# A change to a kernel

A Trainium2 kernel in raw Bass. Each change is traced through the code before it is run; then its result is given, and at the end why.

## The inputs

From the reference program:

~~~python
kernel_name = 'mk_xattn_seq_d4_seqx_r4_5dce55'
~~~

The reference program's inputs, by name, type and shape:

~~~text
x: float32 [2, 1024, 288]
ctx_1152: float32 [2, 154, 288]
mask_BxSxS2_ff0: float32 [2, 1024, 154]
L0_xattn_ln1_g: float32 [288]
L0_xattn_ln1_b: float32 [288]
L0_xattn_wq1: float32 [288, 288]
L0_xattn_bq1: float32 [288]
L0_xattn_wk1: float32 [288, 288]
L0_xattn_bk1: float32 [288]
L0_xattn_wv1: float32 [288, 288]
L0_xattn_bv1: float32 [288]
L0_xattn_wo1: float32 [288, 288]
L0_xattn_bo1: float32 [288]
L0_xattn_ln2_g: float32 [288]
L0_xattn_ln2_b: float32 [288]
L0_xattn_wq2: float32 [288, 288]
L0_xattn_bq2: float32 [288]
L0_xattn_wk2: float32 [288, 288]
L0_xattn_bk2: float32 [288]
L0_xattn_wv2: float32 [288, 288]
L0_xattn_bv2: float32 [288]
L0_xattn_wo2: float32 [288, 288]
L0_xattn_bo2: float32 [288]
L0_xattn_ln3_g: float32 [288]
L0_xattn_ln3_b: float32 [288]
L0_xattn_wfc1: float32 [1152, 288]
L0_xattn_bfc1: float32 [1152]
L0_xattn_wfc2: float32 [288, 1152]
L0_xattn_bfc2: float32 [288]
L1_xattn_ln1_g: float32 [288]
L1_xattn_ln1_b: float32 [288]
L1_xattn_wq1: float32 [288, 288]
L1_xattn_bq1: float32 [288]
L1_xattn_wk1: float32 [288, 288]
L1_xattn_bk1: float32 [288]
L1_xattn_wv1: float32 [288, 288]
L1_xattn_bv1: float32 [288]
L1_xattn_wo1: float32 [288, 288]
L1_xattn_bo1: float32 [288]
L1_xattn_ln2_g: float32 [288]
L1_xattn_ln2_b: float32 [288]
L1_xattn_wq2: float32 [288, 288]
L1_xattn_bq2: float32 [288]
L1_xattn_wk2: float32 [288, 288]
L1_xattn_bk2: float32 [288]
L1_xattn_wv2: float32 [288, 288]
L1_xattn_bv2: float32 [288]
L1_xattn_wo2: float32 [288, 288]
L1_xattn_bo2: float32 [288]
L1_xattn_ln3_g: float32 [288]
L1_xattn_ln3_b: float32 [288]
L1_xattn_wfc1: float32 [1152, 288]
L1_xattn_bfc1: float32 [1152]
L1_xattn_wfc2: float32 [288, 1152]
L1_xattn_bfc2: float32 [288]
L2_xattn_Wq: float32 [288, 288]
L2_xattn_Wk: float32 [288, 288]
L2_xattn_Wv: float32 [288, 288]
L2_xattn_Wo: float32 [288, 288]
L2_xattn_Wk_vip: float32 [288, 288]
L2_xattn_Wv_vip: float32 [288, 288]
L2_xattn_Wo_vip: float32 [288, 288]
L3_xattn_Wq: float32 [288, 288]
L3_xattn_Wk: float32 [288, 288]
L3_xattn_Wv: float32 [288, 288]
L3_xattn_Wo: float32 [288, 288]
L3_xattn_Wk_vip: float32 [288, 288]
L3_xattn_Wv_vip: float32 [288, 288]
L3_xattn_Wo_vip: float32 [288, 288]
~~~

## The kernel

This version passes the check below. Parts that the changes do not touch are left out, as marked.

~~~python
from contextlib import ExitStack
import concourse.bass as bass
from concourse import mybir
F32 = mybir.dt.float32
BF16 = mybir.dt.bfloat16
ALU = mybir.AluOpType
ACT = mybir.ActivationFunctionType
AX = mybir.AxisListType
P = 128
B, S, C = 2, 1024, 288
H, D = 16, 18
FF = 1152
S2 = 154
NVIP = 68
NT = S // P
KC = 96
CT = C // KC
FT = FF // KC
ZR = 9
KZ = KC + ZR
ZQ = 6
KQ = KC + ZQ
QKV = 3 * C
R1 = (QKV + 3 * C + FF) // KC
R2 = C // KC
O_WO, O_Q2, O_O2, O_F1, O_F2 = QKV, QKV + C, QKV + 2 * C, QKV + 3 * C, QKV + 3 * C + FF
OALL = O_F2 + C
MR = 4
SK = MR + 6 * D
VW = 32
MAGIC = 12582912.0
QSCALE = float(D) ** -0.5
def dims(ap, pattern, **sizes):
    return ap.rearrange(pattern, **sizes)
# ... lines 35 to 54 left out
class Stage:
    def __init__(self, name, sem):
        self.acc_ready = sem(f"{name}_acc_ready")
        self.acc_free = sem(f"{name}_acc_free")
        self.x_ready = sem(f"{name}_x_ready")
        self.hi_ready = sem(f"{name}_hi_ready")
        self.r_ready = sem(f"{name}_r_ready")
# ... lines 62 to 67 left out
        self.v_done = sem(f"{name}_v_done")
        self.in_ready = sem(f"{name}_in_ready")
        self.inT_ready = sem(f"{name}_inT_ready")
        self.inT_done = sem(f"{name}_inT_done")
def xattn_stack(nc, x, ctxT, mask, maskT, wrows, wfc2, bias, lng, lnb, wkvT, bkv, w23T, out, scratch):
    with ExitStack() as ctx:
        def sb(name, shape, dt=F32):
            return ctx.enter_context(nc.sbuf_tensor(name, shape, dt))
        def sem(name):
            return ctx.enter_context(nc.semaphore(name))
        xs = sb("xs", [P, B, NT, C])
        weights = sb("weights", [P, (CT * O_F2 + FT * C) // 2])
        w1T = dims(weights[:, 0:CT * O_F2 // 2].bitcast(BF16), "p (c o) -> p c o", c=CT)
# ... lines 81 to 123 left out
        RW = R1 + R2
# ... lines 125 to 134 left out
        MK = S2 // 2
# ... lines 136 to 148 left out
        FQ = (FF + ZR + 1) // 2
        ffq = [arena[:, o + j * FQ:o + (j + 1) * FQ].bitcast(BF16) for j in range(2)]
        o += 2 * FQ
        FP = FT * P // 2
        ffT = [dims(arena[:, o + j * FP:o + (j + 1) * FP].bitcast(BF16), "p (c n) -> p c n", c=FT) for j in range(2)]
        fin = [work[:, j * 2 * C:(j + 1) * 2 * C] for j in range(2)]
        finT = [work[0:KC, 4 * C + j * 6 * P:4 * C + (j + 1) * 6 * P] for j in range(2)]
        ps = ctx.enter_context(nc.psum_tensor("ps", [P, 8, 512], F32))
        def bank(n, parts=P):
            return ps[0:parts, n, :]
        def bank_bf(n, parts=P):
            return ps[0:parts, n, :].bitcast(BF16)
        def heads_of(ap, copies):
            return dims(ap, "p (h d) -> p h d", h=H).unsqueeze(2).to_broadcast([ap.shape[0], H, copies, D])
        def stack_q(j, slot, copies):
            v = stk[:, j % 3, 0, :, MR + slot * D:MR + (slot + copies) * D]
            return dims(v, "p h (r d) -> p h r d", r=copies)
        def stack_k(j, slot, copies, parts=P):
            v = stk[0:parts, j % 3, 1, :, MR:SK]
            v = dims(v, "p h (r d) -> p h r d", r=6)
            return v[:, :, slot:slot + 2 * copies - 1:2, :]
        def stack_psum(first, width=P):
            v = dims(ps[0:SK, first:first + 2, :].bitcast(BF16), "p a (h n) -> p (a h) n", h=H // 2)
            return v[:, :, 0:width]
# ... lines 173 to 211 left out
        kv = {k: {n: sem(f"{k}_{n}") for n in ("kv_begin", "kv_mm", "kv_stk", "kv_tr", "kv_done")}
              for k in ("cross", "vip")}
        st_qkv, st_q2, st_q3 = Stage("qkv", sem), Stage("q2", sem), Stage("q3", sem)
        st_out = Stage("out", sem)
        at_self = Attention("self", sem, [(t * P, P) for t in range(NT)], S, 1, 2)
# ... lines 217 to 220 left out
        def stand(engine, semaphore, value):
            engine.wait_ge(semaphore, value)
            engine.sem_inc(passed[engine.engine.name], 1)
        @block.sync
        def _(sp):
            for b in range(B):
                sp.dma_start(xs[:, b], x[b].rearrange("(t p) c -> p t c", p=P)).then_inc(x_loaded, 16)
            with sp.Fori(0, 2) as l:
                sp.wait_ge(prep_begin, l + 1)
# ... lines 230 to 254 left out
            for b in range(B):
                sp.dma_start(out[b].rearrange("(t p) c -> p t c", p=P), xs[:, b]).then_inc(stored, 16)
            sp.wait_ge(stored, 16 * B)
        @block.gpsimd
        def _(pool):
# ... lines 260 to 269 left out
            def rstd_of(m):
                pool.wait_ge(var_ready, m + 1)
                pool.tensor_tensor(rstd[:, :], vpe[:, :], mhalf[:, :], ALU.pow).then_inc(rstd_ready, 1)
            def add_bias(b, it, c, i, o0):
                stand(pool, scale_ready, it * 5 + c + 1)
                pool.tensor_tensor(xs[:, b], xs[:, b],
                                   bias_row[:, o0:o0 + C].unsqueeze(1).to_broadcast([P, NT, C]),
                                   ALU.add).then_inc(xb_done, 1)
            def head_values(at, src, it):
                def one(h, j, n, first):
                    stand(pool, at.ot_ready, n + 1 if first else n)
                    pool.tensor_copy(vhead[:, j, 0:src.shape[1], 0:D + 1], src[:, :, h, :]).then_inc(at.vh_ready, 1)
                one(0, 0, it * H, True)
                one(1, 1, it * H + 1, False)
                with pool.Fori(1, H // 2) as u_pair:
                    u = pool.snap(u_pair * 2)
                    for j in range(2):
                        one(u + j, j, pool.snap(it * H + u + j), False)
            with pool.Fori(0, 2) as l:
                with pool.Fori(0, B) as b:
# ... lines 290 to 293 left out
                    for t in range(NT):
                        pool.wait_ge(st_qkv.x_ready, g0 + t + 1)
                        pool.tensor_tensor(values[:, t, :, 0:D],
                                           dims(prod[:, t % 2, 2 * C:QKV], "p (h d) -> p h d", h=H),
                                           dims(bias_row[:, 2 * C:QKV], "p (h d) -> p h d", h=H),
                                           ALU.add).then_inc(st_qkv.v_done, 1)
                    pool.drain()
                    head_values(at_self, values, it)
# ... lines 302 to 313 left out
        def _(act):
            act.sem_inc(at_self.exp_done, 2)
            act.sem_inc(at_cross.exp_done, 2)
            act.sem_inc(at_vip.exp_done, 2)
            act.sem_inc(st_qkv.tk_free, 1)
            act.sem_inc(ft_free, 1)
            for s in (at_self, at_cross, at_vip):
                act.sem_inc(s.ot_ready, 1)
            act.wait_ge(consts_ready, 1)
            def scale_rows(n, src):
                act.wait_ge(scale_ready, n + 1)
                for t in range(NT):
                    act.activation(hbuf[:, t], src[:, t], ACT.Identity, bias=magic[:, 0:1],
                                   scale=rs[:, t:t + 1]).then_inc(y_ready, 1)
            def split_hi(st, j, g, keys):
                act.wait_ge(st.x_ready, g + 1)
                if not keys and j >= 3:
                    act.wait_ge(st.tq_ready, g - 2)
                ins = act.activation(stack_q(j, 0, 3), heads_of(prod[:, j % 2, 0:C], 3), ACT.Copy)
                if keys:
                    ins = act.activation(stack_k(j, 1, 3), heads_of(prod[:, j % 2, C:2 * C], 3), ACT.Copy)
                ins.then_inc(st.hi_ready, 1)
            def split_mid(st, j, g, keys):
                act.wait_ge(st.r_ready, g + 1)
                ins = act.activation(stack_q(j, 3, 2), heads_of(prod[:, j % 2, 0:C], 2), ACT.Copy)
                if keys:
                    ins = act.activation(stack_k(j, 2, 2), heads_of(prod[:, j % 2, C:2 * C], 2), ACT.Copy)
                ins.then_inc(st.mid_ready, 1)
            def attend(at, it):
                KT = at.KT
                def exp(n, j, kt):
                    k0, kn = at.key_tiles[kt]
                    slot = (j * KT + kt) % 4
                    act.wait_ge(at.scores_ready, n * KT + kt + 1)
                    act.wait_ge(at.pv_done, n * KT + kt + 1)
                    act.activation(probs[0:kn, slot, :], dims(ps[0:kn, 2 * (kt % 2):2 * (kt % 2) + 2, :], "p a n -> p (a n)"),
                                   ACT.Exp).then_inc(at.exp_done, 1)
                def copy_rows(h, n):
                    act.wait_ge(at.rows_ready, n + 1)
                    act.activation(qstk[0:at.rows, h, :], bank_bf(7, at.rows), ACT.Copy).then_inc(at.rows_done, 1)
                def copy_out(n):
                    w = 256 * at.groups
                    act.wait_ge(at.pv_done, n * KT + KT + 4)
                    act.activation(oT[:, 0:w], ps[:, 6, 0:w], ACT.Copy).then_inc(at.ot_ready, 1)
                def unit(h, n, j, more, before):
                    exp(n, j, 0)
                    if before:
                        copy_out(n - 1)
                    if more:
                        copy_rows(h + 1, n + 1)
                    for kt in range(1, KT):
                        exp(n, j, kt)
                copy_rows(0, it * H)
                unit(0, it * H, 0, True, False)
                unit(1, it * H + 1, 1, True, True)
                with act.Fori(1, H // 2 - 1) as u_pair:
                    u = act.snap(u_pair * 2)
                    for j in range(2):
                        unit(u + j, act.snap(it * H + u + j), j, True, True)
                unit(H - 2, it * H + H - 2, 0, True, True)
                unit(H - 1, it * H + H - 1, 1, False, True)
                copy_out(it * H + H - 1)
            with act.Fori(0, 2) as l:
                act.wait_ge(wscale_ready, l + 1)
                with act.Fori(0, R1 // 6) as r_six:
                    r = act.snap(r_six * 6)
                    for k in range(6):
                        act.activation(wst1[:, r + k], wst1[:, r + k], ACT.Identity, bias=magic[0:KC, 0:1],
                                       scale=wstat[0:KC, 3, bass.ds(r + k, 1)]).then_inc(wy_ready, 1)
                for r in range(R2):
                    act.activation(wst2[:, r], wst2[:, r], ACT.Identity, bias=magic[0:KC, 0:1],
                                   scale=wstat[0:KC, 3, R1 + r:R1 + r + 1]).then_inc(wy_ready, 1)
                with act.Fori(0, B) as b:
                    it = act.snap(l * B + b)
                    scale_rows(it * 5, hbuf)
                    g0 = act.snap(it * NT)
                    for step in range(NT + 3):
                        if 0 <= step - 1 < NT:
                            split_mid(st_qkv, step - 1, g0 + step - 1, True)
                        if step >= 3:
                            t = step - 3
                            act.wait_ge(st_qkv.tk_ready, g0 + t + 1)
                            act.activation(kstk[0:SK, :, t * P:(t + 1) * P], stack_psum(6), ACT.Copy)\
                                .then_inc(st_qkv.tk_free, 1)
                        if step < NT:
                            split_hi(st_qkv, step, g0 + step, True)
                    attend(at_self, it)
                    scale_rows(it * 5 + 1, attn)
                    scale_rows(it * 5 + 2, hbuf)
                    for step in range(NT + 1):
                        if step:
                            split_mid(st_q2, step - 1, g0 + step - 1, False)
                        if step < NT:
                            split_hi(st_q2, step, g0 + step, False)
                    attend(at_cross, it)
                    scale_rows(it * 5 + 3, attn)
                    scale_rows(it * 5 + 4, hbuf)
                    with act.Fori(0, NT // 2) as t_pair:
                        t = act.snap(t_pair * 2)
                        g = [act.snap(it * NT + t + j) for j in range(2)]
                        for j in range(2):
                            act.wait_ge(f_in, g[j] + 1)
                            act.activation(ff[j], ff[j], ACT.Gelu).then_inc(f_out, 1)
                        for j in range(2):
                            act.wait_ge(f_scale, g[j] + 1)
                            act.activation(ff[j], ff[j], ACT.Identity, bias=magic[:, 0:1],
                                           scale=rs2[:, j:j + 1]).then_inc(f_y, 1)
                        for j in range(2):
                            act.wait_ge(ft_ready, g[j] + 1)
                            act.activation(dims(ffT[j][0:KZ], "p c n -> p (c n)"),
                                           dims(ps[0:KZ, 6:8, :].bitcast(BF16), "p a n -> p (a n)")[:, 0:FT * P],
                                           ACT.Copy).then_inc(ft_free, 1)
            with act.Fori(0, 2) as l:
                with act.Fori(0, B) as b:
                    it = act.snap(l * B + b)
                    act.wait_ge(ctx_begin, it + 1)
                    g0 = act.snap(it * NT)
                    for step in range(NT + 2):
                        if step < NT:
                            if step >= 2:
                                act.wait_ge(st_q3.inT_ready, g0 + step - 1)
                            act.activation(fin[step % 2][:, 0:C], xs[:, b, step], ACT.Copy).then_inc(st_q3.in_ready, 1)
                        if step >= 2:
                            split_mid(st_q3, step - 2, g0 + step - 2, False)
                        if 1 <= step <= NT:
                            split_hi(st_q3, step - 1, g0 + step - 1, False)
                    attend(at_vip, it)
                    act.wait_ge(at_vip.a_done, it * H + H + 2)
                    with act.Fori(0, NT // 2) as t_pair:
                        t = act.snap(t_pair * 2)
                        g = [act.snap(it * NT + t + j) for j in range(2)]
                        for j in range(2):
                            act.wait_ge(st_out.inT_ready, g[j] + 1)
                            act.activation(fin[j][:, 0:C], attn[:, t + j], ACT.Copy)
                            act.activation(fin[j][:, C:2 * C], attn_vip[:, t + j], ACT.Copy)\
                                .then_inc(st_out.in_ready, 1)
        @block.tensor
        def _(pe):
            pe.wait_ge(ident_ready, 2)
            pe.wait_ge(consts_ready, 1)
            def transpose_q8(n):
                for t in range(NT):
                    pe.wait_ge(q8_tile, n * NT + t + 1)
                    for c in range(CT - 1):
                        k = 2 * (t % 4) + c
                        ins = pe.transpose(bank_bf(t // 4, KC)[:, k * P:(k + 1) * P],
                                           q8[:, t, c * KC:(c + 1) * KC], ident[:, :])
                    if t % 4 == 3:
                        ins.then_inc(q8t_psum, 1)
                pe.wait_ge(q8_ready, n + 1)
                for t in range(NT):
                    ins = pe.transpose(bank_bf(2, KQ)[:, t * P:(t + 1) * P], q8[:, t, (CT - 1) * KC:], ident[:, :])
                ins.then_inc(q8t_psum, 1)
            def linear(t, dst, o0, width):
                for c in range(CT):
                    k = KQ if c == CT - 1 else KC
                    ins = pe.matmul(dst, q8T[0:k, c, t, :], w1T[0:k, c, o0:o0 + width],
                                    start=(c == 0), stop=(c == CT - 1))
                return ins
            def transpose_stack(st, j, g, which, first, ready, free):
                pe.wait_ge(free, g + 1)
                for h in range(H):
                    ins = pe.transpose(stack_psum(first)[:, h], stk[:, j % 3, which, h, :], ident[:, :])
                ins.then_inc(ready, 1)
            def project_out(n, o0, idx):
                with pe.Fori(0, NT // 2) as t_pair:
                    t = pe.snap(t_pair * 2)
                    for j in range(2):
                        g = pe.snap(idx * NT + t + j)
                        pe.wait_ge(q8t_ready, n * 3 + 3)
                        pe.wait_ge(lin_free, g + 1)
                        linear(t + j, ps[:, 2 * j, 0:C], o0, C).then_inc(lin_ready, 1)
            def keys_values(kind, it, loaded, need, weights_of):
                s = kv[kind]
                at = at_cross if kind == "cross" else at_vip
                pe.wait_ge(loaded, need)
                pe.wait_ge(s["kv_begin"], it + 1)
                for kt, (k0, kn) in enumerate(at.key_tiles):
                    for which in range(2):
                        for c in range(CT):
                            ins = pe.matmul(ps[0:kn, 2 * kt + which, 0:C], ctxT_sb[:, c, k0:k0 + kn],
                                            weights_of(kt, which, c), start=(c == 0), stop=(c == CT - 1))
                    ins.then_inc(s["kv_mm"], 1)
                for kt, (k0, kn) in enumerate(at.key_tiles):
                    pe.wait_ge(s["kv_stk"], it * 2 + kt + 1)
                    for h in range(H):
                        ins = pe.transpose(stack_psum(4 + 2 * kt, kn)[:, h], stk[0:kn, kt, 1, h, :], ident[0:kn, 0:kn])
                    ins.then_inc(s["kv_tr"], 1)
            def attend(at, it, kk):
                KT, NP1 = at.KT, at.steps
                per = NP1 // KT
                def pass1(h, n, i):
                    pe.wait_ge(at.pass1_free, n * NP1 + i + 1)
                    if at.key_len == S:
                        t, half = i // 2, i % 2
                        ins = pe.matmul(bank(4 + i % 2), qstk[0:SK, h, t * P:(t + 1) * P],
                                        kk[0:SK, h, half * 512:(half + 1) * 512], start=True, stop=True)
                    else:
                        for k in range(2):
                            t = 2 * i + k
                            ins = pe.matmul(ps[:, 4 + i % 2, 256 * k:256 * k + S2], qstk[0:SK, h, t * P:(t + 1) * P],
                                            kk[0:SK, h, 0:S2], start=True, stop=True)
                    ins.then_inc(at.pass1_ready, 1)
                def rows(n, j):
                    pe.wait_ge(at.parts_ready, n + 1)
                    for t in range(NT):
                        ins = pe.transpose(bank_bf(7, at.rows)[:, t * P:(t + 1) * P],
                                           mparts[:, j, t, 0:at.rows], ident[:, :])
                    ins.then_inc(at.rows_ready, 1)
                def scores(h, n, kt):
                    k0, kn = at.key_tiles[kt]
                    pe.wait_ge(at.exp_done, n * KT + kt + 1)
                    for half in range(2):
                        dst = ps[0:kn, 2 * (kt % 2) + half, :]
                        masked_too = at is at_cross
                        ins = pe.matmul(dst, kk[0:SK, h, k0:k0 + kn], qstk[0:SK, h, half * 512:(half + 1) * 512],
                                        start=True, stop=not masked_too)
                        if masked_too:
                            for r in range(3):
# ... lines 533 to 535 left out
                def products(n, j, kt):
# ... lines 537 to 544 left out
                    for q in range(4):
                        ins = pe.matmul(ps[32 * q:32 * q + VW, 6, o0:o0 + S // 4],
                                        vhead[0:kn, j, kt, :], probs[0:kn, slot, q * S // 4:(q + 1) * S // 4],
                                        start=first, stop=(at.groups == 2 or kt == KT - 1), skip_group_check=True)
                    ins.then_inc(at.pv_done, 1)
                def turn_out(n):
                    pe.wait_ge(at.ot_ready, n + 2)
                    for k in range(2 * at.groups):
                        ins = pe.transpose(ps[:, 7, k * P:(k + 1) * P], oT[:, k * P:(k + 1) * P], identf[:, :])
                    ins.then_inc(at.otr_ready, 1)
# ... lines 555 to 567 left out
                            products(n - 1, 1 - j, KT - 1)
                        if kt == 0 and more:
                            pe.wait_ge(at.a_done, n + 1)
                            rows(n + 1, 1 - j)
                        if kt == min(2, KT - 1) and before:
                            if more:
                                pe.wait_ge(at.rows_done, n + 2)
                            else:
                                pe.wait_ge(at.a_done, n + 1)
                            turn_out(n - 1)
                n0 = pe.snap(it * H)
                for i in range(NP1):
                    pass1(0, n0, i)
                for i in range(NP1):
                    pass1(1, n0 + 1, i)
                pe.wait_ge(at.a_done, n0 + 2)
                rows(n0, 0)
                unit(0, n0, 0, True, True, False)
                unit(1, n0 + 1, 1, True, True, True)
                with pe.Fori(1, H // 2 - 1) as u_pair:
                    u = pe.snap(u_pair * 2)
                    for j in range(2):
                        unit(u + j, pe.snap(it * H + u + j), j, True, True, True)
                unit(H - 2, n0 + H - 2, 0, False, True, True)
                unit(H - 1, n0 + H - 1, 1, False, False, True)
                products(n0 + H - 1, 1, KT - 1)
                pe.wait_ge(at.a_done, n0 + H + 1)
                turn_out(n0 + H - 1)
            with pe.Fori(0, 2) as l:
                stand(pe, wscale_ready, l + 1)
                pe.transpose(ps[0:R1 + R2, 4, 0:KC], wstat[0:KC, 2, :], identf[0:KC, 0:KC]).then_inc(swt_psum, 1)
                stand(pe, qw_ready, 2 * l + 1)
                with pe.Fori(0, R1 // 2) as r_pair:
                    r = pe.snap(r_pair * 2)
                    for j in range(2):
                        pe.wait_ge(wt_free, l * R1 + r + j + 1)
                        for c in range(CT):
                            ins = pe.matmul(ps[0:KZ, j, c * KC:(c + 1) * KC], qw1[:, r + j, c * KC:c * KC + KZ],
                                            ident[0:KC, 0:KC], start=True, stop=True)
                        ins.then_inc(wt_ready, 1)
                stand(pe, qw_ready, 2 * l + 2)
                for r in range(R2):
                    pe.wait_ge(wt2_free, l * R2 + r + 1)
                    for c in range(FT):
                        ins = pe.matmul(ps[0:KZ, 5 + c // 4, (c % 4) * KC:(c % 4 + 1) * KC],
                                        qw2[:, r, c * KC:c * KC + KZ], ident[0:KC, 0:KC], start=True, stop=True)
                    ins.then_inc(wt2_ready, 1)
                with pe.Fori(0, B) as b:
                    it = pe.snap(l * B + b)
                    transpose_q8(it * 5)
                    g0 = pe.snap(it * NT)
                    pe.wait_ge(q8t_ready, it * 15 + 3)
                    for step in range(NT + 2):
                        if step < NT:
                            j = step % 2
                            pe.wait_ge(st_qkv.acc_free, g0 + step + 1)
                            linear(step, ps[:, 2 * j, 0:432], 0, 432)
                            linear(step, ps[:, 2 * j + 1, 0:432], 432, 432).then_inc(st_qkv.acc_ready, 1)
                        if step >= 2:
                            t = step - 2
                            pe.wait_ge(st_qkv.stk_ready, g0 + t + 1)
                            transpose_stack(st_qkv, t, g0 + t, 0, 4, st_qkv.tq_ready, st_qkv.tq_free)
                            transpose_stack(st_qkv, t, g0 + t, 1, 6, st_qkv.tk_ready, st_qkv.tk_free)
                    pe.wait_ge(st_qkv.tq_free, it * NT + NT + 1)
                    pe.wait_ge(st_qkv.tk_free, it * NT + NT + 1)
                    attend(at_self, it, kstk)
                    transpose_q8(it * 5 + 1)
                    project_out(it * 5 + 1, O_WO, it * 2)
                    keys_values("cross", it, cross_loaded, it * 80 + 80,
                                lambda kt, which, c: wkv[:, c, which * C:(which + 1) * C])
                    transpose_q8(it * 5 + 2)
                    pe.wait_ge(q8t_ready, (it * 5 + 2) * 3 + 3)
                    for step in range(NT + 2):
                        if step < NT:
                            pe.wait_ge(st_q2.acc_free, g0 + step + 1)
                            linear(step, ps[:, 2 * (step % 2), 0:C], O_Q2, C).then_inc(st_q2.acc_ready, 1)
                        if step >= 2:
                            t = step - 2
                            pe.wait_ge(st_q2.stk_ready, g0 + t + 1)
                            transpose_stack(st_q2, t, g0 + t, 0, 4 + 2 * (t % 2), st_q2.tq_ready, st_q2.tq_free)
                    pe.wait_ge(st_q2.tq_free, it * NT + NT + 2)
                    pe.wait_ge(kv["cross"]["kv_done"], it * 2 + 2)
                    pe.wait_ge(mask_parts, it + 1)
                    attend(at_cross, it, kstk2)
                    transpose_q8(it * 5 + 3)
                    project_out(it * 5 + 3, O_O2, it * 2 + 1)
                    transpose_q8(it * 5 + 4)
                    with pe.Fori(0, NT // 2) as t_pair:
                        t = pe.snap(t_pair * 2)
                        g = [pe.snap(it * NT + t + j) for j in range(2)]
                        pe.wait_ge(q8t_ready, (it * 5 + 4) * 3 + 3)
                        for j in range(2):
                            pe.wait_ge(f_free, g[j] + 1)
                            for k in range(3):
                                w = FF // 3
                                ins = linear(t + j, ps[:, 3 * j + k, 0:w], O_F1 + k * w, w)
                            ins.then_inc(f1_ready, 1)
                        for j in range(2):
                            pe.wait_ge(f_q, g[j] + 1)
                            pe.wait_ge(ft_free, g[j] + 1)
                            for c in range(FT):
                                ins = pe.transpose(bank_bf(6 + c // 8, KZ)[:, (c % 8) * P:(c % 8 + 1) * P],
                                                   ffq[j][:, c * KC:c * KC + KZ], ident[:, :])
                            ins.then_inc(ft_ready, 1)
                        for j in range(2):
                            pe.wait_ge(ft_free, g[j] + 2)
                            for c in range(FT):
                                k = KZ if c == FT - 1 else KC
                                ins = pe.matmul(ps[:, 3 * j, 0:C], ffT[j][0:k, c, :], w2T[0:k, c, :],
                                                start=(c == 0), stop=(c == FT - 1))
                            ins.then_inc(f2_ready, 1)
            with pe.Fori(0, 2) as l:
                with pe.Fori(0, B) as b:
                    it = pe.snap(l * B + b)
                    pe.wait_ge(w23_loaded, l * 16 + 16)
                    keys_values("vip", it, ctx_loaded, it * 16 + 16,
                                lambda kt, which, c: w23[0:KC, c, (3 + 2 * kt + which) * C:(4 + 2 * kt + which) * C])
                    g0 = pe.snap(it * NT)
                    for step in range(NT + 3):
                        if step < NT:
                            j = step % 2
                            pe.wait_ge(st_q3.in_ready, g0 + step + 1)
                            if step >= 2:
                                pe.wait_ge(st_q3.x_ready, g0 + step - 1)
                            for c in range(CT):
                                ins = pe.transpose(ps[0:KC, j, c * P:(c + 1) * P], fin[j][:, c * KC:(c + 1) * KC], identf[:, :])
                            ins.then_inc(st_q3.inT_ready, 1)
                        if 1 <= step <= NT:
                            j = (step - 1) % 2
                            pe.wait_ge(st_q3.inT_done, g0 + step)
                            for c in range(CT):
                                ins = pe.matmul(ps[:, 2 + j, 0:C], finT[j][:, c * P:(c + 1) * P], w23[0:KC, c, 0:C],
                                                start=(c == 0), stop=(c == CT - 1))
                            ins.then_inc(st_q3.acc_ready, 1)
                        if step >= 3:
                            t = step - 3
                            pe.wait_ge(st_q3.stk_ready, g0 + t + 1)
                            transpose_stack(st_q3, t, g0 + t, 0, 4 + 2 * (t % 2), st_q3.tq_ready, st_q3.tq_free)
                    pe.wait_ge(st_q3.tq_free, it * NT + NT + 2)
                    pe.wait_ge(kv["vip"]["kv_done"], it * 2 + 2)
                    attend(at_vip, it, kstk2)
                    with pe.Fori(0, NT // 2) as t_pair:
                        t = pe.snap(t_pair * 2)
                        g = [pe.snap(it * NT + t + j) for j in range(2)]
                        for j in range(2):
                            pe.wait_ge(st_out.in_ready, g[j] + 1)
                            pe.wait_ge(st_out.acc_free, g[j] + 1)
                            for c in range(2 * CT):
                                ins = pe.transpose(ps[0:KC, 2 * j + c // 4, (c % 4) * P:(c % 4 + 1) * P],
                                                   fin[j][:, c * KC:(c + 1) * KC], identf[:, :])
                            ins.then_inc(st_out.inT_ready, 1)
                        for j in range(2):
                            pe.wait_ge(st_out.inT_done, g[j] + 1)
                            for c in range(2 * CT):
                                o0 = C + (c // CT) * C
                                ins = pe.matmul(ps[:, 4 + j, 0:C], finT[j][:, c * P:(c + 1) * P],
                                                w23[0:KC, c % CT, o0:o0 + C], start=(c == 0), stop=(c == 2 * CT - 1))
                            ins.then_inc(st_out.acc_ready, 1)
        @block.vector
        def _(dve):
            for s in (at_self, at_cross, at_vip):
                dve.sem_inc(s.pass1_free, 2)
                dve.sem_inc(s.a_done, 2)
                dve.sem_inc(s.pv_done, 4)
            for s in (st_qkv, st_q2, st_q3):
                if s is not st_q3:
                    dve.sem_inc(s.acc_free, 2)
                dve.sem_inc(s.tq_free, 1 if s is st_qkv else 2)
            dve.sem_inc(st_out.acc_free, 2)
            dve.sem_inc(st_out.inT_ready, 2)
            dve.sem_inc(st_qkv.v_done, 2)
            dve.sem_inc(lin_free, 2)
            dve.sem_inc(f_free, 2)
            dve.sem_inc(wt_free, 2)
            dve.sem_inc(wt2_free, 1)
            dve.memset(magic[:, :], MAGIC)
            dve.memset(stk[:, :, :, :, 0:MR], 0.0)
            dve.memset(values2[:, :, :, :], 1.0)
            dve.drain()
            dve.memset(stk[:, :, 1, :, 0:2], 1.0).then_inc(consts_ready, 1)
            dve.wait_ge(x_loaded, 16 * B)
            def integer_parts(dst, whole, left, n):
                wide = [whole.shape[0], whole.shape[1], 3]
                ins = dve.tensor_copy(dst[:, :, 0:3], whole.unsqueeze(2).to_broadcast(wide))
                dve.drain()
                if n == 3:
                    dve.tensor_tensor(left, whole, dst[:, :, 0], ALU.subtract)
                ins = dve.tensor_tensor(dst[:, :, 3:6], whole.unsqueeze(2).to_broadcast(wide), dst[:, :, 0:3], ALU.subtract)
                if n == 3:
                    dve.drain()
                    ins = dve.tensor_tensor(dst[:, :, 6:9], left.unsqueeze(2).to_broadcast(wide), dst[:, :, 3:6], ALU.subtract)
                return ins
# ... lines 760 to 777 left out
            def weight_integers(w, qw, a, b, width):
                dve.drain()
                dve.tensor_scalar(qw[:, :, 0:width], w, -128.0, 127.0, ALU.max, ALU.min)
                z, left = wstat[0:KC, 4, a:b], [wstat[0:KC, k, a:b] for k in (6, 7)]
                zdst = dims(qw[:, :, width:width + ZR], "p r (i k) -> p r i k", i=3)
                for k, src in enumerate((z, left[0], left[1])):
                    ins = dve.tensor_copy(zdst[:, :, :, k], src.unsqueeze(2).to_broadcast([KC, b - a, 3]))
                    if k < 2:
                        dve.drain()
                        dve.tensor_tensor(left[k], src, zdst[:, :, 0, k], ALU.subtract)
                        dve.drain()
                ins.then_inc(qw_ready, 1)
            def quantise(n, src, norm=None):
                if norm:
# ... lines 792 to 808 left out
                    src = hbuf
                dve.tensor_reduce(amax[:, :], src, AX.X, ALU.max, apply_absolute_value=True)
                dve.drain()
                dve.tensor_scalar(sc[:, :], amax[:, :], 1.0 / 127.0, 1e-8, ALU.mult, ALU.add)
# ... lines 813 to 826 left out
            def leftover(st, j, g, keys):
                dve.wait_ge(st.hi_ready, g + 1)
                ins = dve.tensor_tensor(dims(prod[:, j % 2, 0:C], "p (h d) -> p h d", h=H), dims(prod[:, j % 2, 0:C], "p (h d) -> p h d", h=H),
                                        stack_q(j, 0, 1)[:, :, 0], ALU.subtract)
                if keys:
                    ins = dve.tensor_tensor(dims(prod[:, j % 2, C:2 * C], "p (h d) -> p h d", h=H), dims(prod[:, j % 2, C:2 * C], "p (h d) -> p h d", h=H),
                                            stack_k(j, 1, 1)[:, :, 0], ALU.subtract)
                ins.then_inc(st.r_ready, 1)
            def low_part(st, j, g, keys):
                dve.wait_ge(st.mid_ready, g + 1)
                ins = dve.tensor_tensor(stack_q(j, 5, 1)[:, :, 0], dims(prod[:, j % 2, 0:C], "p (h d) -> p h d", h=H),
                                        stack_q(j, 3, 1)[:, :, 0], ALU.subtract)
                if keys:
                    ins = dve.tensor_tensor(stack_k(j, 0, 1)[:, :, 0], dims(prod[:, j % 2, C:2 * C], "p (h d) -> p h d", h=H),
                                            stack_k(j, 2, 1)[:, :, 0], ALU.subtract)
                ins.then_inc(st.stk_ready, 1)
            def copy_queries(st, t, g):
                first = 4 if st is st_qkv else 4 + 2 * (t % 2)
                dve.wait_ge(st.tq_ready, g + 1)
                dve.tensor_copy(qstk[0:SK, :, t * P:(t + 1) * P], stack_psum(first)).then_inc(st.tq_free, 1)
            def project_out(b, idx, m, o0):
                stand(dve, xb_done, m + 1)
                with dve.Fori(0, NT // 2) as t_pair:
# ... lines 850 to 856 left out
                    for j in range(2):
                        dve.tensor_tensor(xs[:, b, t + j], xs[:, b, t + j], prod[:, j, 0:C], ALU.add)
                    dve.drain()
            def keys_values(kind, it):
                s = kv[kind]
                at = at_cross if kind == "cross" else at_vip
                dve.drain().then_inc(s["kv_begin"], 1)
                for kt, (k0, kn) in enumerate(at.key_tiles):
                    dve.wait_ge(s["kv_mm"], it * 2 + kt + 1)
                    keys, vals = ps[0:kn, 2 * kt, 0:C], ps[0:kn, 2 * kt + 1, 0:C]
                    kx = prod[0:kn, kt, 0:C]
                    kh = dims(kx, "p (h d) -> p h d", h=H)
                    vh = dims(vals, "p (h d) -> p h d", h=H)
                    if kind == "cross":
                        dve.tensor_tensor(kx, keys, bkv_sb[0:kn, 0:C], ALU.add)
                        dve.tensor_tensor(values2[0:kn, kt, :, 0:D], vh, dims(bkv_sb[0:kn, C:2 * C], "p (h d) -> p h d", h=H), ALU.add)
                    else:
                        dve.tensor_copy(kx, keys)
                        dve.tensor_copy(values2[0:kn, kt, :, 0:D], vh)
                    dve.drain()
                    dve.tensor_copy(stack_k(kt, 1, 3, kn), heads_of(kx, 3))
                    dve.drain()
                    dve.tensor_tensor(kh, kh, stack_k(kt, 1, 1, kn)[:, :, 0], ALU.subtract)
                    dve.drain()
                    dve.tensor_copy(stack_k(kt, 2, 2, kn), heads_of(kx, 2))
                    dve.drain()
                    dve.tensor_tensor(stack_k(kt, 0, 1, kn)[:, :, 0], kh, stack_k(kt, 2, 1, kn)[:, :, 0], ALU.subtract)\
                        .then_inc(s["kv_stk"], 1)
                for kt, (k0, kn) in enumerate(at.key_tiles):
                    dve.wait_ge(s["kv_tr"], it * 2 + kt + 1)
                    dve.tensor_copy(kstk2[0:SK, :, k0:k0 + kn], stack_psum(4 + 2 * kt, kn)).then_inc(s["kv_done"], 1)
            def attend(at, it, outs):
# ... lines 889 to 921 left out
                def normalise(h, n):
                    dve.wait_ge(at.otr_ready, n + 1)
                    o = [dims(ps[:, 7, k * 256:(k + 1) * 256], "p (a q w) -> p q a w", a=2, w=VW) for k in range(at.groups)]
                    r = [dims(rec[:, k], "p (q a) -> p q a", a=2) for k in range(at.groups)]
                    for k in range(at.groups):
                        dve.reciprocal(r[k], o[k][:, :, :, D])
                    dve.drain()
                    for k in range(at.groups):
                        dst = dims(outs[k][:, :, bass.ds(h * D, D)], "p (q a) d -> p q a d", a=2)
                        ins = dve.tensor_tensor(dst, o[k][:, :, :, 0:D], r[k].unsqueeze(3).to_broadcast([P, 4, 2, D]), ALU.mult)
                    ins.then_inc(at.a_done, 1)
                def unit(h, n, j, ahead, before):
                    cut = NP1 // 2 if KT > 2 else NP1
                    if ahead:
                        for i in range(cut):
                            pass1(n + 2, j, i)
                    if before:
                        normalise(h - 1, n - 1)
                    if ahead:
                        for i in range(cut, NP1):
                            pass1(n + 2, j, i)
                        parts(j)
                n0 = dve.snap(it * H)
                for j in range(2):
                    for i in range(NP1):
                        pass1(n0 + j, j, i)
                    parts(j)
                unit(0, n0, 0, True, False)
                unit(1, n0 + 1, 1, True, True)
                with dve.Fori(1, H // 2 - 1) as u_pair:
                    u = dve.snap(u_pair * 2)
                    for j in range(2):
                        unit(u + j, dve.snap(it * H + u + j), j, True, True)
                unit(H - 2, n0 + H - 2, 0, False, True)
                unit(H - 1, n0 + H - 1, 1, False, True)
                normalise(H - 1, n0 + H - 1)
                dve.drain()
            with dve.Fori(0, 2) as l:
# ... lines 960 to 988 left out
                for row in (sw_row, bias_row):
                    for o0 in (0, O_Q2):
                        dve.tensor_scalar(row[:, o0:o0 + C], row[:, o0:o0 + C], QSCALE, None, ALU.mult)
                dve.drain()
                with dve.Fori(0, B) as b:
                    it = dve.snap(l * B + b)
                    quantise(it * 5, xs[:, b], (it * 3, 0, 1e-6))
                    g0 = dve.snap(it * NT)
                    for step in range(NT + 3):
                        j = step % 2
                        if 0 <= step - 2 < NT:
                            low_part(st_qkv, step - 2, g0 + step - 2, True)
                        if step >= 3:
                            copy_queries(st_qkv, step - 3, g0 + step - 3)
                        if step < NT:
                            if step < 2:
                                dve.drain()
                            else:
                                dve.wait_ge(st_qkv.stk_ready, g0 + step - 1)
                            dve.wait_ge(st_qkv.acc_ready, g0 + step + 1)
                            dve.wait_ge(st_qkv.v_done, g0 + step + 1)
                            dve.scalar_tensor_tensor(out=dims(prod[:, j], "p (a n) -> p a n", a=2), in0=ps[:, 2 * j:2 * j + 2, 0:432],
                                                     scalar=sc[:, step:step + 1], in1=dims(sw_row[:, 0:QKV], "p (a n) -> p a n", a=2),
                                                     op0=ALU.mult, op1=ALU.mult).then_inc(st_qkv.acc_free, 1)
                        if 0 <= step - 1 < NT:
                            leftover(st_qkv, step - 1, g0 + step - 1, True)
                        if step < NT:
                            dve.wait_ge(st_qkv.acc_free, g0 + step + 3)
                            dve.tensor_tensor(prod[:, j, 0:2 * C], prod[:, j, 0:2 * C], bias_row[:, 0:2 * C], ALU.add)\
                                .then_inc(st_qkv.x_ready, 1)
                    attend(at_self, it, [attn])
                    dve.drain().then_inc(cross_begin, 1)
# ... lines 1021 to 1031 left out
                    dve.drain()
                    quantise(it * 5 + 2, xs[:, b], (it * 3 + 1, 1, 1e-5))
                    for step in range(NT + 3):
                        j = step % 2
                        if 0 <= step - 2 < NT:
                            low_part(st_q2, step - 2, g0 + step - 2, False)
                        if step >= 3:
                            copy_queries(st_q2, step - 3, g0 + step - 3)
                        if step < NT:
                            if step < 2:
                                dve.drain()
                            else:
                                dve.wait_ge(st_q2.stk_ready, g0 + step - 1)
                            dve.wait_ge(st_q2.acc_ready, g0 + step + 1)
                            dve.scalar_tensor_tensor(out=prod[:, j, 0:C], in0=ps[:, 2 * j, 0:C],
                                                     scalar=sc[:, step:step + 1], in1=sw_row[:, O_Q2:O_Q2 + C],
                                                     op0=ALU.mult, op1=ALU.mult).then_inc(st_q2.acc_free, 1)
                        if 0 <= step - 1 < NT:
                            leftover(st_q2, step - 1, g0 + step - 1, False)
                        if step < NT:
                            dve.wait_ge(st_q2.acc_free, g0 + step + 3)
                            dve.tensor_tensor(prod[:, j, 0:C], prod[:, j, 0:C], bias_row[:, O_Q2:O_Q2 + C], ALU.add)\
                                .then_inc(st_q2.x_ready, 1)
                    attend(at_cross, it, [attn])
                    quantise(it * 5 + 3, attn)
                    project_out(b, it * 2 + 1, it * 3 + 1, O_O2)
                    dve.drain()
                    quantise(it * 5 + 4, xs[:, b], (it * 3 + 2, 2, 1e-5))
                    stand(dve, xb_done, it * 3 + 3)
                    with dve.Fori(0, NT // 2) as t_pair:
# ... lines 1062 to 1072 left out
                        for j in range(2):
                            dve.wait_ge(f_out, g[j] + 1)
                            dve.tensor_reduce(amax2[:, j:j + 1], ff[j], AX.X, ALU.max, apply_absolute_value=True)
                            dve.drain()
                            dve.tensor_scalar(sc2[:, j:j + 1], amax2[:, j:j + 1], 1.0 / 127.0, 1e-8, ALU.mult, ALU.add)
# ... lines 1078 to 1090 left out
                        for j in range(2):
                            dve.tensor_tensor(xs[:, b, t + j], xs[:, b, t + j], prod[:, j, 0:C], ALU.add)
                        dve.drain()
                    dve.drain()
# ... lines 1095 to 1097 left out
            with dve.Fori(0, 2) as l:
                dve.drain().then_inc(layer_begin, 1)
                with dve.Fori(0, B) as b:
# ... lines 1101 to 1104 left out
                    for step in range(NT + 4):
                        if step < NT:
                            j = step % 2
                            dve.wait_ge(st_q3.inT_ready, g0 + step + 1)
                            dve.tensor_copy(finT[j][:, 0:CT * P], ps[0:KC, j, 0:CT * P]).then_inc(st_q3.inT_done, 1)
                        if 0 <= step - 3 < NT:
                            low_part(st_q3, step - 3, g0 + step - 3, False)
                        if step >= 4:
                            copy_queries(st_q3, step - 4, g0 + step - 4)
                        elif step == 3:
                            dve.drain()
                        if 1 <= step <= NT:
                            j = (step - 1) % 2
                            if step >= 3:
                                dve.wait_ge(st_q3.stk_ready, g0 + step - 2)
                            dve.wait_ge(st_q3.acc_ready, g0 + step)
                            dve.tensor_scalar(prod[:, j, 0:C], ps[:, 2 + j, 0:C], QSCALE, None, ALU.mult).then_inc(st_q3.x_ready, 1)
                        if 0 <= step - 2 < NT:
                            leftover(st_q3, step - 2, g0 + step - 2, False)
                    attend(at_vip, it, [attn, attn_vip])
                    with dve.Fori(0, NT // 2) as t_pair:
                        t = dve.snap(t_pair * 2)
                        g = [dve.snap(it * NT + t + j) for j in range(2)]
                        for j in range(2):
                            dve.wait_ge(st_out.inT_ready, g[j] + 3)
                            dve.tensor_copy(finT[j][:, 0:512], ps[0:KC, 2 * j, :])
                            dve.tensor_copy(finT[j][:, 512:768], ps[0:KC, 2 * j + 1, 0:256]).then_inc(st_out.inT_done, 1)
                        for j in range(2):
                            dve.wait_ge(st_out.acc_ready, g[j] + 1)
                            dve.tensor_tensor(xs[:, b, t + j], xs[:, b, t + j], ps[:, 4 + j, 0:C], ALU.add).then_inc(st_out.acc_free, 1)
            dve.drain().then_inc(x_final, 1)
_INS = ["x", "ctxT", "mask", "maskT", "wrows", "wfc2", "bias", "lng", "lnb", "wkvT", "bkv", "w23T"]
def kernel(**inputs):
# ... lines 1138 to 1141 left out
    def both(names):
        return np.stack([np.concatenate([a[f"L{n}_xattn_{w}"] for w in names], axis=0) for n in (0, 1)])
    def across(layers, names):
        return np.stack([np.concatenate([a[f"L{n}_xattn_{w}"].T for w in names], axis=1) for n in layers])
# ... lines 1146 to 1161 left out
    for name in _INS:
        v = np.ascontiguousarray(arrays[name])
        named[f"in_{name}_dram"] = v
        args.append(nc.dram_tensor(f"in_{name}_dram", v.shape, mybir.dt.from_np(v.dtype), kind="ExternalInput").ap())
    out = nc.dram_tensor("out_dram", (B, S, C), F32, kind="ExternalOutput").ap()
    scratch = nc.dram_tensor("weight_scales_dram", (1, OALL), F32, kind="Internal").ap()
# ... lines 1168 to 1171 left out
~~~

## The check

Each version is built for the chip and then run in the instruction-level simulator with its race detector on. The run must end, and the outputs must be finite and agree with the reference within bounds. A version can fail by a data race, a semaphore race, a deadlock, NaN or inf, wrong values, a read of memory that it has not written, or a refusal by the build. The simulator fills memory that was never written with NaN and refuses most reads of bytes that still belong to an earlier tile.

## Change 1, to the kernel above

~~~diff
--- before.py
+++ after.py
@@ -388,13 +388,13 @@
                     scale_rows(it * 5, hbuf)
                     g0 = act.snap(it * NT)
                     for step in range(NT + 3):
-                        if 0 <= step - 1 < NT:
-                            split_mid(st_qkv, step - 1, g0 + step - 1, True)
                         if step >= 3:
                             t = step - 3
                             act.wait_ge(st_qkv.tk_ready, g0 + t + 1)
                             act.activation(kstk[0:SK, :, t * P:(t + 1) * P], stack_psum(6), ACT.Copy)\
                                 .then_inc(st_qkv.tk_free, 1)
+                        if 0 <= step - 1 < NT:
+                            split_mid(st_qkv, step - 1, g0 + step - 1, True)
                         if step < NT:
                             split_hi(st_qkv, step, g0 + step, True)
                     attend(at_self, it)
@@ -428,11 +428,12 @@
                     it = act.snap(l * B + b)
                     act.wait_ge(ctx_begin, it + 1)
                     g0 = act.snap(it * NT)
-                    for step in range(NT + 2):
-                        if step < NT:
-                            if step >= 2:
-                                act.wait_ge(st_q3.inT_ready, g0 + step - 1)
-                            act.activation(fin[step % 2][:, 0:C], xs[:, b, step], ACT.Copy).then_inc(st_q3.in_ready, 1)
+                    for step in range(-1, NT + 2):
+                        t = step + 1
+                        if t < NT:
+                            if t >= 2:
+                                act.wait_ge(st_q3.inT_ready, g0 + t - 1)
+                            act.activation(fin[t % 2][:, 0:C], xs[:, b, t], ACT.Copy).then_inc(st_q3.in_ready, 1)
                         if step >= 2:
                             split_mid(st_q3, step - 2, g0 + step - 2, False)
                         if 1 <= step <= NT:
@@ -617,12 +618,13 @@
                     transpose_q8(it * 5)
                     g0 = pe.snap(it * NT)
                     pe.wait_ge(q8t_ready, it * 15 + 3)
-                    for step in range(NT + 2):
-                        if step < NT:
-                            j = step % 2
-                            pe.wait_ge(st_qkv.acc_free, g0 + step + 1)
-                            linear(step, ps[:, 2 * j, 0:432], 0, 432)
-                            linear(step, ps[:, 2 * j + 1, 0:432], 432, 432).then_inc(st_qkv.acc_ready, 1)
+                    for step in range(-1, NT + 2):
+                        if step + 1 < NT:
+                            t = step + 1
+                            j = t % 2
+                            pe.wait_ge(st_qkv.acc_free, g0 + t + 1)
+                            linear(t, ps[:, 2 * j, 0:432], 0, 432)
+                            linear(t, ps[:, 2 * j + 1, 0:432], 432, 432).then_inc(st_qkv.acc_ready, 1)
                         if step >= 2:
                             t = step - 2
                             pe.wait_ge(st_qkv.stk_ready, g0 + t + 1)
@@ -637,10 +639,11 @@
                                 lambda kt, which, c: wkv[:, c, which * C:(which + 1) * C])
                     transpose_q8(it * 5 + 2)
                     pe.wait_ge(q8t_ready, (it * 5 + 2) * 3 + 3)
-                    for step in range(NT + 2):
-                        if step < NT:
-                            pe.wait_ge(st_q2.acc_free, g0 + step + 1)
-                            linear(step, ps[:, 2 * (step % 2), 0:C], O_Q2, C).then_inc(st_q2.acc_ready, 1)
+                    for step in range(-1, NT + 2):
+                        if step + 1 < NT:
+                            t = step + 1
+                            pe.wait_ge(st_q2.acc_free, g0 + t + 1)
+                            linear(t, ps[:, 2 * (t % 2), 0:C], O_Q2, C).then_inc(st_q2.acc_ready, 1)
                         if step >= 2:
                             t = step - 2
                             pe.wait_ge(st_q2.stk_ready, g0 + t + 1)
@@ -683,17 +686,20 @@
                     keys_values("vip", it, ctx_loaded, it * 16 + 16,
                                 lambda kt, which, c: w23[0:KC, c, (3 + 2 * kt + which) * C:(4 + 2 * kt + which) * C])
                     g0 = pe.snap(it * NT)
-                    for step in range(NT + 3):
-                        if step < NT:
-                            j = step % 2
-                            pe.wait_ge(st_q3.in_ready, g0 + step + 1)
-                            if step >= 2:
-                                pe.wait_ge(st_q3.x_ready, g0 + step - 1)
+                    for step in range(-1, NT + 3):
+                        if step + 1 < NT:
+                            t = step + 1
+                            j = t % 2
+                            pe.wait_ge(st_q3.in_ready, g0 + t + 1)
+                            if t >= 2:
+                                pe.wait_ge(st_q3.inT_done, g0 + t - 1)
                             for c in range(CT):
                                 ins = pe.transpose(ps[0:KC, j, c * P:(c + 1) * P], fin[j][:, c * KC:(c + 1) * KC], identf[:, :])
                             ins.then_inc(st_q3.inT_ready, 1)
                         if 1 <= step <= NT:
                             j = (step - 1) % 2
+                            if step >= 3:
+                                pe.wait_ge(st_q3.x_ready, g0 + step - 2)
                             pe.wait_ge(st_q3.inT_done, g0 + step)
                             for c in range(CT):
                                 ins = pe.matmul(ps[:, 2 + j, 0:C], finT[j][:, c * P:(c + 1) * P], w23[0:KC, c, 0:C],
~~~

### Trace

1. The hunks, in order.
 - Hunk 1, ACT qkv loop: the copy from banks 6 and 7 to `kstk` (waits `tk_ready`, increments `tk_free`) now precedes `split_mid`, which touches `prod`, `stk`, `r_ready` and `mid_ready`.
 - Hunk 2, ACT q3 loop: the range starts at -1. The `fin[t % 2]` write uses t = step + 1 and touches `inT_ready` and `in_ready`.
 - Hunk 3, PE qkv loop: `linear` runs one tile further ahead. It touches banks 0 to 3, `acc_free` and `acc_ready`.
 - Hunk 4, PE q2 loop: the same shift, on banks 0 and 2.
 - Hunk 5, PE q3 loop: the input transposes (banks 0 and 1) run one tile further ahead. Their `x_ready` wait becomes `inT_done >= g0 + t - 1`. The matmul (banks 2 and 3) gains `x_ready >= g0 + step - 2` from step 3.

2. Hunk 1, slot reuse. `split_hi` at step 3 writes `stk` slot 0, which tile 0 used. With `keys` true it has no `tq_ready` wait, so it depends on the copy's `act.wait_ge(st_qkv.tk_ready, g0 + t + 1)` with t = 0. That wait still stands before `split_hi`. PE issues the Q transposes before the K transposes, and the Trainium skill's tensor-engine page says matmuls complete in program order, so `tk_ready` covers both. `split_mid` at step 3 writes slot 2, which belongs to tile 2 and whose K and Q parts have not yet been transposed. No hazard appears in the slots.

3. Hunk 1, can ACT block itself by holding back `split_mid(s-1)`? At s = 5 the copy of tile 2 needs PE's K transposes of tile 2.
 - Those need `stk_ready` for tile 2, from `low_part` at DVE step 4. That needs `mid_ready` for tile 2, from ACT step 3.
 - They need `tk_free >= g0+3`. The initial 1 plus the copies of tiles 0 and 1 (ACT steps 3 and 4) give it.
 - They come after the Q transposes, which need `tq_free >= g0+3`, met by `copy_queries` of tile 1 at DVE step 4, right after `low_part(2)`.
 - DVE step 3 ends with `leftover(2)`, which needs `hi_ready` from ACT step 2.
 Nothing in this chain needs `split_mid(4)`. At step 8 the copy is tile 5 and the mid part is tile 7, with the same distances. At steps 9 and 10 only the copies of tiles 6 and 7 remain. `prod` reuse is also kept: DVE overwrites `prod[:, j]` only after `dve.wait_ge(st_qkv.stk_ready, g0 + step - 1)`, which follows `mid_ready`.

4. Hunk 3, banks. Step -1 runs tile 0 into banks 0 and 1, step 0 tile 1 into 2 and 3, and step 1 tile 2 into 0 and 1 after `acc_free >= g0 + 3`. The counter starts at 2, so this needs the evacuation of tile 0. Tile 3 needs `g0 + 4`, the evacuation of tile 1. The last, tile 7 at step 6, needs `g0 + 8`, the evacuation of tile 5. Each wait guards exactly the bank pair reused. The stack transposes stay on banks 4 to 7. Tiles 0 and 1 have the same predecessor as before, `pe.wait_ge(q8t_ready, it * 15 + 3)`.

5. Hunk 3, deadlock. PE step s issues `linear(s+1)` before the transposes of tile s-2. At s = 4, tile 5 needs DVE's evacuation of tile 3 at DVE step 3. DVE step 3 needs `low_part(1)` (ACT mid 1, ACT step 2), `copy_queries(0)` (`tq_ready` from PE step 2), `acc_ready` of tile 3 (PE step 2) and `v_done >= g0+4`. The last is the initial 2 plus Pool tiles 0 and 1, which need only `x_ready` of those tiles. All precede PE step 4. ACT's copy at step s waits for PE step s-1, whose `linear(s)` needs evacuation s-2. That evacuation is at DVE step s-2, which does not depend on ACT step s. Combined with step 3, no cycle forms. Steps 8 and 9 transpose tiles 6 and 7, so every tile still runs once.

6. Hunk 4. Tile t goes to bank 2*(t%2) under `acc_free >= g0+t+1`, giving the same arithmetic. ACT's `split_hi` for j = 3 waits `tq_ready >= g0+1`, tile 0, issued at PE step 2 after `linear(3)`. That linear needs evacuation 1 at DVE step 1. The transpose needs `stk_ready` 0 at the head of DVE step 2, from ACT mid 0 at step 1. It closes without touching ACT step 3. Stacks alternate between banks 4/5 and 6/7, away from 0 and 2.

7. Hunk 2. Tile 0 fills `fin[0]` at step -1 and tile 1 fills `fin[1]` at step 0, both directly after `ctx_begin`, as earlier. Tile 2 overwrites `fin[0]` after `inT_ready >= g0+1`, meaning tile 0's transposes are complete. Tile 7, at step 6, waits `g0+6`, which is tile 5. At step 7, t = 8 is skipped. The split calls keep steps 1 to 9.

8. Hunk 5, PSUM. The transpose of tile 2 writes bank 0 after `inT_done >= g0+1`, so DVE's read of tile 0 there is over. Tile 7 waits `g0+6`, tile 5, on the same bank 1. The matmul of tile step-1 at step 3 writes bank 2 again after `x_ready >= g0+1`, the evacuation of tile 0. At step 8, tile 7 into bank 3 waits `g0+6`, tile 5. The removed `x_ready` wait is thus replaced for both bank pairs. `keys_values` used banks 0 to 3 before this loop, but PE passed `kv_stk`, which DVE raises after reading them.

9. Hunk 5, `finT`. Previously `inT_ready` for tile t followed PE's matmul of tile t-2. Now transpose 2 is at step 1 ahead of matmul 0, so `inT_ready >= g0+3` no longer shows that `finT[0]` has been read. Does DVE overwrite it early? DVE writes tile 2 at its step 2. Its step 1 has already executed `dve.wait_ge(st_q3.acc_ready, g0 + step)` with step = 1, which is raised by matmul 0. In general DVE step t-1 waits `acc_ready >= g0+t-1`, the matmul of tile t-2. For tile 7, step 6 waits for tile 5. The waits stand in DVE's queue before the copy, so the overwrite is ordered.

10. Hunks 2 and 5, deadlock. PE step s needs `in_ready` for tile s+1, from ACT step s. At s = 5 ACT must have finished `split_mid(2)` and `split_hi(3)` of step 4. `split_hi(3)` needs `x_ready` 3 at DVE step 4, from matmul 3 at PE step 4, and `tq_ready` for tile 0, from PE step 3. `split_mid(2)` needs `leftover(2)` at the end of DVE step 4. DVE step 4 needs `inT_ready` 4 (PE step 3), `low_part(1)` from ACT step 3, and `copy_queries(0)` from PE step 3. All are earlier. ACT's own fin wait for tile 6 is tile 4's transpose, PE step 3. PE's stack transpose of tile 2 at step 5 needs `low_part(2)` at DVE step 5, after `mid_ready` from ACT step 4 and `inT_ready` for tile 5 from PE step 4. No cycle. Step 10 transposes tile 7.

11. Semaphores and names. In the printed lines, `st_q3.x_ready` and `st_q3.inT_done` are raised only by DVE, in order, so each threshold means one tile. The reassigned `t` and `j` are set before each use, and neither `keys_values` lambda captures them. Operands keep their shapes and engines. Parts of `__init__`, `attend` and `quantise` are left out; the verdict does not rest on them.

12. Weighing. No fault was followed to a failure. The riskiest new overlap is DVE's `finT` copy against the now later matmul of tile t-2, held by `dve.wait_ge(st_q3.acc_ready, g0 + step)` one DVE step earlier. The forecast is that the run ends with the same values and no race.

Verdict before the run: it passes the check (chance of passing: 93 in 100).

### Result

The version passed the check.

## Why change 1 passed

A near version deadlocked:

~~~text
DeadlockException: Deadlock detected!
simulate(): machine quiescent with 7 timeline(s) still parked — deadlock:
  Core 0: PE waits for ACT, ACT waits for DVE, DVE waits for PE.
  The program has branches, so an instruction said to be still to come may never run.
  Core 0: PE is stuck at I-4963 (EventSemaphore, just before kernel.py:696): q3_in_ready (Sem198) is 2 and must be >= 3. ACT I-1272 (Activation, kernel.py:435) adds 1 on each pass of its loop, and ACT is stuck in that loop at I-1285; 7 more instructions would add to it.
[cut]
~~~

From that version to this one:

~~~diff
--- before.py
+++ after.py
@@ -429,9 +429,10 @@
                     act.wait_ge(ctx_begin, it + 1)
                     g0 = act.snap(it * NT)
-                    for step in range(NT + 2):
-                        if step < NT:
-                            if step >= 2:
-                                act.wait_ge(st_q3.inT_ready, g0 + step - 1)
-                            act.activation(fin[step % 2][:, 0:C], xs[:, b, step], ACT.Copy).then_inc(st_q3.in_ready, 1)
+                    for step in range(-1, NT + 2):
+                        t = step + 1
+                        if t < NT:
+                            if t >= 2:
+                                act.wait_ge(st_q3.inT_ready, g0 + t - 1)
+                            act.activation(fin[t % 2][:, 0:C], xs[:, b, t], ACT.Copy).then_inc(st_q3.in_ready, 1)
                         if step >= 2:
                             split_mid(st_q3, step - 2, g0 + step - 2, False)
~~~

The change most easily breaks at PE's q3 input transposes, which now run one tile earlier. At PE step 1, t = 2 and `pe.wait_ge(st_q3.in_ready, g0 + t + 1)` needs `g0+3`. This wait stands before matmul 0 in PE's order.

In the near version, ACT filled `fin` for tile 2 only at its step 2, after the `split_hi` of tile 0 at step 1. That call waits for `x_ready` of tile 0, which DVE raises after `acc_ready` from matmul 0. PE, ACT and DVE therefore wait in a ring. The message names that ring, with `q3_in_ready (Sem198) is 2 and must be >= 3`. It names PE's semaphore only; the ACT and DVE waits are the likely ones read from the code.

In this version `for step in range(-1, NT + 2)` with `t = step + 1` makes ACT fill tile 2 at step 1, before that `split_hi`. The fill needs only `inT_ready >= g0+1`, raised at PE step -1. ACT step s thus supplies tile s+1 before it can block on tile s-1, matching PE step s.

The deciding rule comes from the code: a producer's program order must not put a wait that depends on the consumer's later work ahead of the increment that the consumer needs first. The message confirms it for the near version.

The trace in hindsight. The forecast was right. Step 10 decided it: "PE step s needs `in_ready` for tile s+1, from ACT step s." It traced s = 5 and found no cycle, but did not run s = 1, the trip where the near version stopped; the same dependence covers it.

Step 3 has one false phrase: "DVE step 3 ends with `leftover(2)`". After it comes the `bias_row` add that raises `x_ready` for tile 3. Its wait, `acc_free >= g0+6`, is met by DVE's own evacuation of tile 3, so the conclusion stands.

The pass settles the doubts over `finT` reuse in step 9 and the bank waits in steps 4, 6 and 8 for the simulator; a chip was not run. No verdict rested on left-out lines.

To carry over. When a consumer loop is moved one tile ahead across engines, check on its first trips that the producer raises the needed semaphore before any wait of its own that depends on the consumer's later work in that step.
